# A change to a kernel

A Trainium2 kernel in Tile for eight cores. Each change is traced through the code before it is run; then its result is given, and at the end why.

## The inputs

From the reference program:

~~~python
kernel_name = 'mk_vit_tower_d1_tok_img768_r4_5b4ac8'
~~~

The reference program's inputs, by name, type and shape, before any split over the cores:

~~~text
x: bfloat16 [64, 3, 224, 224]
L0_tok_W_lin: bfloat16 [192, 768]
L0_tok_b_lin: bfloat16 [192]
L0_tok_cls_token: bfloat16 [1, 192]
L0_attn_Wq: bfloat16 [192, 192]
L0_attn_bq: bfloat16 [192]
L0_attn_Wk: bfloat16 [192, 192]
L0_attn_bk: bfloat16 [192]
L0_attn_Wv: bfloat16 [192, 192]
L0_attn_bv: bfloat16 [192]
L0_ffn_posembed: bfloat16 [16, 192]
L0_ffn_pos_w: bfloat16 [192, 192]
L0_ffn_pos_b: bfloat16 [192]
L0_ffn_gate_w: bfloat16 [192, 192]
L0_ffn_gate_b: bfloat16 [192]
L0_ffn_eg_w: bfloat16 [16, 96, 192]
L0_ffn_eu_w: bfloat16 [16, 96, 192]
L0_ffn_ed_w: bfloat16 [16, 192, 192]
L0_ffn_sg_w: bfloat16 [192, 384]
L0_ffn_su_w: bfloat16 [192, 384]
L0_ffn_sd_w: bfloat16 [384, 192]
L0_ffn_ln_g: bfloat16 [192]
L0_ffn_ln_b: bfloat16 [192]
L0_ffn_m1_w: bfloat16 [192, 192]
L0_ffn_m1_b: bfloat16 [192]
L0_ffn_m2_w: bfloat16 [192, 192]
L0_ffn_m2_b: bfloat16 [192]
~~~

## The kernel

This version passes the check below.

~~~python
import math
import concourse.bass as bass
import concourse.tile as tile
from concourse import mybir
from concourse.masks import make_identity
F32 = mybir.dt.float32
BF = mybir.dt.bfloat16
I32 = mybir.dt.int32
I16 = mybir.dt.int16
ALU = mybir.AluOpType
ACT = mybir.ActivationFunctionType
D = 192
C = 96
NIMG = 8
TOK = 197
T = NIMG * TOK
NT = T // 128
REM = T - NT * 128
E = 16
NLB = E * REM // 128
L0 = REM
PB = 11
HMAX = 13.9
HSTEP = HMAX / (1 << (PB - 1))
KMID = float(1 << 19)
KHALF = 519000.0
MAGIC = 12582912.0
GSHARE = 0.25
KBUFS = 3
XBUFS = 1
def input_shard_spec():
    return {"x": (("core_a", "core_b", "hbm"), None, None, None)}
def _stages(n, keep):
    st = []
    p = 1
    while p < n:
        k = p
        while k >= 1:
            prs = []
            for x in range(n):
                if k == p:
                    ok = (x // k) % 2 == 0
                else:
                    q = x % (2 * p)
                    ok = (q // k) % 2 == 1 and q + k < 2 * p
                if ok and x + k < n:
                    prs.append(x)
            moves = []
            prs = [x for x in prs if x // (2 * p) * 2 * p + p < n]
            if 2 * p > n:
                if k == p // 2:
                    moves = [x for x in prs if x >= keep]
                    prs = [x for x in prs if x < keep]
                elif k == p:
                    prs = [x for x in prs if x < n - p]
                else:
                    prs = [x for x in prs if x + k < n - (p - keep)]
            if prs:
                st.append((k, prs, moves))
            k //= 2
        p *= 2
    live = set(range(keep))
    res = []
    for k, prs, moves in reversed(st):
        both, mx, mn = [], [], []
        after = set(live)
        moves = [x for x in moves if x in live]
        live -= set(moves)
        mvsrc = {x + k for x in moves}
        for x in prs:
            a, b = x in live, (x + k) in live
            if a and b:
                both.append(x)
            elif a:
                mx.append(x)
            elif b:
                mn.append(x)
        for x in both + mx + mn:
            live.add(x)
            live.add(x + k)
        live |= mvsrc
        wrote = set(both) | set(mx) | {x + k for x in both + mn} | set(moves)
        res.append((k, both, mx, mn, sorted(after - wrote), moves))
    return res[::-1]
def _groups(xs):
    xs = sorted(xs)
    runs = []
    for x in xs:
        if runs and runs[-1][0] + runs[-1][1] == x:
            runs[-1][1] += 1
        else:
            runs.append([x, 1])
    def fold(items):
        out = []
        i = 0
        while i < len(items):
            x0, key = items[i]
            n, step = 1, 0
            j = i + 1
            while j < len(items) and items[j][1] == key:
                d = items[j][0] - items[j - 1][0]
                if n == 1:
                    step = d
                elif d != step:
                    break
                n += 1
                j += 1
            out.append((x0, (n, step if n > 1 else 0, key)))
            i = j
        return out
    l1 = fold([(x, r) for x, r in runs])
    l2 = fold(l1)
    res = []
    for x0, (no, so, (nm, sm, r)) in l2:
        res.append((x0, no, so, nm, sm, r))
    return res
STAGES = _stages(D, C)
def _split(both, share):
    n = len(both)
    want = int(n * share + 0.5)
    if want == 0:
        return n
    best = None
    for g in range(max(1, want * 3 // 4), min(n, want * 5 // 4 + 1) + 1):
        cost = len(_groups(both[:n - g])) * 69 + len(_groups(both[n - g:])) * 140 + abs(g - want) * 16
        if best is None or cost < best[0]:
            best = (cost, n - g)
    return best[1]
def _wires(t, g, b, shift=0):
    x0, no, so, nm, sm, r = g
    ap = [list(t.ap[0])]
    if no > 1:
        ap.append([so * b, no])
    if nm > 1:
        ap.append([sm * b, nm])
    ap.append([1, r * b])
    return bass.AP(t.tensor, t.offset + (x0 + shift) * b, ap)
def _plan(share):
    res = []
    for k, both, mx, mn, cp, mv in STAGES:
        nd = _split(both, share) if share > 0 else len(both)
        res.append((k, _groups(both + mx), _groups(both[:nd] + mn), _groups(both[nd:]), _groups(cp), _groups(mv)))
    return res
PLANS = {s: _plan(s) for s in (0.0, GSHARE)}
NST = len(STAGES)
def kernel(tc, ins, outs):
    nc = tc.nc
    out = outs[0]
    from contextlib import ExitStack
    with ExitStack() as es:
        cp = es.enter_context(tc.sbuf_pool(name="const", bufs=1))
        wk = es.enter_context(tc.sbuf_pool(name="work", bufs=2))
        pp = es.enter_context(tc.psum_pool(name="ps", bufs=1))
        def ps(tag, shape, dt=F32, bufs=1):
            return pp.tile(shape, dt, name=tag, tag=tag, bufs=bufs)
        pre_es = ExitStack()
        pre = pre_es.enter_context(tc.sbuf_pool(name="pre", bufs=1))
        ident = cp.tile([128, 128], BF, name="ident")
        make_identity(nc, ident[:])
        identf = cp.tile([128, 128], F32, name="identf")
        nc.vector.tensor_copy(out=identf[:], in_=ident[:])
        def load(name, shape, src, eng=None, dt=BF, pool=None):
            t = (pool or cp).tile(shape, dt, name=name)
            (eng or nc.sync).dma_start(out=t[:], in_=src)
            return t
        kc = "(c p) f -> p c f"
        wl_nat = load("wl_nat", [C, 2, 768], ins["L0_tok_W_lin"].rearrange(kc, p=C), pool=pre)
        wkn = load("wkn", [C, 2, D], ins["L0_attn_Wk"].rearrange(kc, p=C), nc.scalar, pool=pre)
        wvn = load("wvn", [C, 2, D], ins["L0_attn_Wv"].rearrange(kc, p=C), nc.scalar, pool=pre)
        wq1b = pre.tile([C, 2, D + 1], BF, name="wq1b")
        nc.scalar.dma_start(out=wq1b[:, :, 0:D], in_=ins["L0_attn_Wq"].rearrange(kc, p=C))
        with nc.allow_non_contiguous_dma(reason="bias column"):
            nc.scalar.dma_start(out=wq1b[:, :, D:D + 1], in_=ins["L0_attn_bq"].rearrange("(c p o) -> p c o", p=C, o=1))
        wq1 = cp.tile([C, 2, D + 1], F32, name="wq1")
        nc.gpsimd.tensor_copy(out=wq1[:], in_=wq1b[:])
        bc = cp.tile([33, D], BF, name="bc")
        nc.vector.memset(bc[:], 0.0)
        nc.sync.dma_start(out=bc[0:1, :], in_=ins["L0_tok_b_lin"].rearrange("(o f) -> o f", o=1))
        nc.sync.dma_start(out=bc[32:33, :], in_=ins["L0_tok_cls_token"][:, :])
        aux = cp.tile([33, 99], BF, name="aux")
        nc.vector.memset(aux[:], 0.0)
        nc.vector.memset(aux[0:1, 1:99], 1.0)
        nc.vector.memset(aux[32:33, 0:1], 1.0)
        wkvT = cp.tile([C + 1, 2, 2 * D], F32, name="wkvT")
        bkv = pre.tile([C + 1, 2 * D], BF, name="bkv")
        nc.sync.dma_start(out=bkv[C:C + 1, 0:D], in_=ins["L0_attn_bk"].rearrange("(o f) -> o f", o=1))
        nc.sync.dma_start(out=bkv[C:C + 1, D:2 * D], in_=ins["L0_attn_bv"].rearrange("(o f) -> o f", o=1))
        nc.vector.tensor_copy(out=wkvT[C:C + 1, 1, :], in_=bkv[C:C + 1, :])
        wT = cp.tile([C, 8, D], BF, name="wT")
        for c in range(2):
            p = ps("pa", [C, 8, C], BF, 3)
            v = wl_nat[:, c, :].rearrange("p (cs h s) -> p s h cs", h=2, s=8)
            wl_r = pre.tile([C, 8, 2, 48], BF, name="wl_r", bufs=2)
            for h in range(2):
                nc.vector.tensor_copy(out=wl_r[:, :, h, :], in_=v[:, :, h, :])
            for s in range(8):
                nc.tensor.transpose(p[:, s, :], wl_r[:, s, :, :].rearrange("p h c -> p (h c)"), ident[0:C, 0:C])
            nc.vector.tensor_copy(out=wT[:, :, c * C:(c + 1) * C], in_=p[:])
        for wi, wn in enumerate((wkn, wvn)):
            p = ps("pa", [C, 2, D], BF, 3)
            for dc in range(2):
                for ec in range(2):
                    nc.tensor.transpose(p[:, dc, ec * C:(ec + 1) * C], wn[:, ec, dc * C:(dc + 1) * C], ident[0:C, 0:C])
            nc.vector.tensor_copy(out=wkvT[0:C, :, wi * D:(wi + 1) * D], in_=p[:])
        posb = pre.tile([1, D], BF, name="posb")
        nc.scalar.dma_start(out=posb[:], in_=ins["L0_ffn_pos_b"].rearrange("(o f) -> o f", o=1))
        pemb = load("pemb", [E, D], ins["L0_ffn_posembed"][:, :], nc.scalar, pool=pre)
        posw = load("posw", [C, 2, D], ins["L0_ffn_pos_w"].rearrange(kc, p=C), nc.scalar, pool=pre)
        gatew = load("gatew", [C, 2, D], ins["L0_ffn_gate_w"].rearrange(kc, p=C), nc.scalar)
        ones1 = cp.tile([1, 128], BF, name="ones1")
        nc.vector.memset(ones1[:], 1.0)
        p = ps("pa", [C, 2, E], BF, 3)
        for c in range(2):
            nc.tensor.transpose(p[:, c, :], pemb[:, c * C:(c + 1) * C], ident[0:E, 0:E])
        pembT = pre.tile([C, 2, E], BF, name="pembT")
        nc.vector.tensor_copy(out=pembT[:], in_=p[:])
        pl = ps("pa", [E, D], F32, 3)
        for c in range(2):
            nc.tensor.matmul(pl[:], pembT[:, c, :], posw[:, c, :], start=(c == 0), stop=False)
        nc.tensor.matmul(pl[:], ones1[0:1, 0:E], posb[:], start=False, stop=True)
        pmx = pre.tile([E, 1], F32, name="pmx")
        nc.vector.reduce_max(pmx[:], pl[:], axis=mybir.AxisListType.X)
        nc.vector.tensor_scalar(out=pmx[:], in0=pmx[:], scalar1=-1.0, scalar2=None, op0=ALU.mult)
        pe = pre.tile([E, D], F32, name="pe")
        psm = pre.tile([E, 1], F32, name="psm")
        nc.scalar.activation(pe[:], pl[:], ACT.Exp, bias=pmx[:], accum_out=psm[:])
        nc.vector.reciprocal(psm[:], psm[:])
        nc.vector.tensor_scalar(out=pe[:], in0=pe[:], scalar1=psm[:], scalar2=None, op0=ALU.mult)
        pt = ps("pa", [C, 2, E], F32, 3)
        for c in range(2):
            nc.tensor.transpose(pt[:, c, :], pe[:, c * C:(c + 1) * C], identf[0:E, 0:E])
        peT = cp.tile([C, 2, E], F32, name="peT")
        nc.vector.tensor_copy(out=peT[:], in_=pt[:])
        gbr = pre.tile([1, D], BF, name="gbr")
        nc.scalar.dma_start(out=gbr[:], in_=ins["L0_ffn_gate_b"].rearrange("(o f) -> o f", o=1))
        gm = pre.tile([C, 1], F32, name="gm")
        nc.vector.tensor_reduce(gm[:], gatew[:].rearrange("p c f -> p (c f)"), axis=mybir.AxisListType.X, op=ALU.max, apply_absolute_value=True)
        gmT = ps("pa", [1, C], F32, 3)
        nc.tensor.transpose(gmT[:], gm[:], identf[0:C, 0:C])
        g1 = pre.tile([1, 2], F32, name="g1")
        nc.vector.tensor_reduce(g1[:, 0:1], gmT[:], axis=mybir.AxisListType.X, op=ALU.max)
        nc.vector.tensor_reduce(g1[:, 1:2], gbr[:], axis=mybir.AxisListType.X, op=ALU.max, apply_absolute_value=True)
        nc.vector.scalar_tensor_tensor(out=g1[:, 0:1], in0=g1[:, 0:1], scalar=HMAX, in1=g1[:, 1:2], op0=ALU.mult, op1=ALU.add)
        nc.vector.tensor_scalar(out=g1[:, 0:1], in0=g1[:, 0:1], scalar1=1.0 / KHALF, scalar2=1e-20, op0=ALU.mult, op1=ALU.max)
        onesf = pre.tile([1, 128], F32, name="onesf")
        nc.vector.memset(onesf[:], 1.0)
        gpb = ps("pa", [128, 1], F32, 3)
        nc.tensor.matmul(gpb[:], onesf[:], g1[:, 0:1], start=True, stop=True)
        isc = cp.tile([128, 1], F32, name="isc")
        nc.vector.tensor_scalar(out=isc[:], in0=gpb[:], scalar1=1.0 / (1 << PB), scalar2=None, op0=ALU.mult)
        ks = pre.tile([128, 1], F32, name="ks")
        nc.vector.reciprocal(ks[:], gpb[:])
        nc.vector.tensor_scalar(out=peT[:], in0=peT[:], scalar1=ks[0:C, :], scalar2=None, op0=ALU.mult)
        magic = cp.tile([1, 2 * D], BF, name="magic")
        nc.vector.memset(magic[:], MAGIC)
        brow = pre.tile([1, D], F32, name="brow")
        nc.vector.tensor_scalar(out=brow[:], in0=gbr[:], scalar1=ks[0:1, :], scalar2=KMID, op0=ALU.mult, op1=ALU.add)
        gw = cp.tile([C + 1, 2, E, D], F32, name="gw")
        for c in range(2):
            nc.vector.tensor_tensor(
                out=gw[0:C, c, :, :],
                in0=gatew[:, c, :].unsqueeze(1).broadcast_to([C, E, D]),
                in1=peT[:, c, :].unsqueeze(2).broadcast_to([C, E, D]),
                op=ALU.mult,
            )
        for e in range(E):
            nc.scalar.dma_start(out=gw[C:C + 1, 1, e, :], in_=brow[:])
        gf = cp.tile([C + 1, 2, D], F32, name="gf")
        nc.gpsimd.tensor_copy(out=gf[0:C, :, :], in_=gatew[:])
        nc.scalar.dma_start(out=gf[C:C + 1, 1, :], in_=brow[:])
        egw = load("egw", [C, E, D], ins["L0_ffn_eg_w"].rearrange("e p f -> p e f"))
        euw = load("euw", [C, E, D], ins["L0_ffn_eu_w"].rearrange("e p f -> p e f"))
        edw = cp.tile([C, 2, E, D], BF, name="edw")
        for c in range(2):
            nc.sync.dma_start(out=edw[:, c, :, :], in_=ins["L0_ffn_ed_w"][:, c * C:(c + 1) * C, :].rearrange("e p f -> p e f"))
        sgw = load("sgw", [C, 2, 2 * D], ins["L0_ffn_sg_w"].rearrange(kc, p=C))
        suw = load("suw", [C, 2, 2 * D], ins["L0_ffn_su_w"].rearrange(kc, p=C))
        sdw = load("sdw", [C, 4, D], ins["L0_ffn_sd_w"].rearrange(kc, p=C))
        m1w = load("m1w", [C, 2, D], ins["L0_ffn_m1_w"].rearrange(kc, p=C), pool=pre)
        m2w = cp.tile([C + 1, 2, D], BF, name="m2w")
        nc.sync.dma_start(out=m2w[0:C, :, :], in_=ins["L0_ffn_m2_w"].rearrange(kc, p=C))
        nc.sync.dma_start(out=m2w[C:C + 1, 1, :], in_=ins["L0_ffn_m2_b"].rearrange("(o f) -> o f", o=1))
        lng = cp.tile([C, 2], BF, name="lng")
        lnb = cp.tile([C, 2], BF, name="lnb")
        m1b = cp.tile([C, 2], BF, name="m1b")
        with nc.allow_non_contiguous_dma(reason="per-feature vectors"):
            nc.sync.dma_start(out=lng[:], in_=ins["L0_ffn_ln_g"].rearrange("(c p) -> p c", p=C))
            nc.sync.dma_start(out=lnb[:], in_=ins["L0_ffn_ln_b"].rearrange("(c p) -> p c", p=C))
            nc.sync.dma_start(out=m1b[:], in_=ins["L0_ffn_m1_b"].rearrange("(c p) -> p c", p=C))
        m1g = cp.tile([C, 2, D], BF, name="m1g")
        for c in range(2):
            nc.vector.tensor_scalar(out=m1g[:, c, :], in0=m1w[:, c, :], scalar1=lng[:, c:c + 1], scalar2=None, op0=ALU.mult)
        m1bias = cp.tile([C, 2], F32, name="m1bias")
        pb = ps("pa", [C, 2], F32, 3)
        for mc in range(2):
            for c in range(2):
                nc.tensor.matmul(pb[:, mc:mc + 1], m1w[:, c, mc * C:(mc + 1) * C], lnb[:, c:c + 1], start=(c == 0), stop=(c == 1))
        nc.vector.tensor_tensor(out=m1bias[:], in0=pb[:], in1=m1b[:], op=ALU.add)
        nhalf = cp.tile([128, 1], F32, name="nhalf")
        nc.vector.memset(nhalf[:], -0.5)
        def ln_stats(src, m, eps):
            st = wk.tile([128, 6], F32, name="st", bufs=4)
            mv = wk.tile([128, 2], F32, name="mv", bufs=4)
            rs = wk.tile([128, 1], F32, name="rs", bufs=4)
            nb = wk.tile([128, 1], F32, name="nb", bufs=4)
            nc.vector.bn_stats(st[0:m, :], src)
            nc.vector.bn_aggr(mv[0:m, :], st[0:m, :])
            nc.gpsimd.tensor_scalar(out=rs[0:m, :], in0=mv[0:m, 1:2], scalar1=eps, scalar2=None, op0=ALU.add)
            nc.gpsimd.tensor_tensor(out=rs[0:m, :], in0=rs[0:m, :], in1=nhalf[0:m, :], op=ALU.pow)
            nc.vector.scalar_tensor_tensor(out=nb[0:m, :], in0=mv[0:m, 0:1], scalar=-1.0, in1=rs[0:m, :], op0=ALU.mult, op1=ALU.mult)
            return rs, nb
        pre_es.close()
        sp = es.enter_context(tc.sbuf_pool(name="sort", bufs=1))
        x = ins["x"]
        isq = 1.0 / math.sqrt(D)
        hnTs, codes, h2s, hbs, K0s, KFs = {}, {}, {}, {}, {}, {}
        def rows_of(t):
            return REM if t < 0 else 128
        def pieces(g0, m):
            res = []
            a = g0
            while a < g0 + m:
                if a < L0:
                    t, c, e = -1, a, L0
                else:
                    t = (a - L0) // 128
                    c, e = (a - L0) % 128, L0 + (t + 1) * 128
                e = min(e, g0 + m)
                res.append((t, c, a - g0, e - a))
                a = e
            return res
        def slot(t):
            if t not in hnTs:
                nr = rows_of(t)
                sfx = "L" if t < 0 else ""
                nb = 1 if t < 0 else 4
                hnTs[t] = wk.tile([C + 1, 2, nr], F32, name="hnT" + sfx, bufs=nb)
                nc.gpsimd.memset(hnTs[t][C:C + 1, 1, :], 1.0)
                codes[t] = wk.tile([nr, D], I32, name="code" + sfx, bufs=nb)
                h2s[t] = wk.tile([nr, D], F32, name="h2t" + sfx, bufs=1 if t < 0 else 6)
        Xs = {}
        def loadx(n):
            X = wk.tile([C, 16 + 14 * 224], BF, name="X", bufs=XBUFS)
            Xs[n] = X
            nc.gpsimd.memset(X[:, 0:16], 0.0)
            for c in range(3):
                src = x[n, c, :, :].rearrange("(pi si) w -> si pi w", si=16)
                nc.sync.dma_start(out=X[c * 16:c * 16 + 16, 16:].rearrange("p (a w) -> p a w", w=224), in_=src)
                nc.sync.dma_start(
                    out=X[48 + c * 16:64 + c * 16, 16:].rearrange("p (a w) -> p a w", w=224)[:, :, 0:216],
                    in_=src[:, :, 8:224],
                )
        def image(n):
            if n not in Xs:
                loadx(n)
                yield
            X = Xs[n]
            xnT = wk.tile([C + 1, 2, TOK], F32, name="xnT", bufs=1)
            nc.gpsimd.memset(xnT[C:C + 1, 1, :], 1.0)
            hps = [ps("h", [99, D], F32, 2) for _ in range(2)]
            kvs = []
            for k in range(2):
                m = 99 - k
                t0 = 99 * k
                hp = hps[k]
                nc.tensor.matmul(hp[0:m, :], aux[:, k:99], bc[:], start=True, stop=False)
                for s in range(8):
                    o = s + 16 * t0
                    nc.tensor.matmul(hp[0:m, :], X[:, o:o + 16 * (m - 1) + 1:16], wT[:, s, :], start=False, stop=(s == 7))
            yield
            if n + 1 < NIMG and XBUFS > 1:
                loadx(n + 1)
            for k in range(2):
                m = 99 - k
                t0 = 99 * k
                hp = hps[k]
                rs, nb = ln_stats(hp[0:m, :], m, 1e-5)
                yield
                xn = wk.tile([99, D], F32, name="xn", bufs=2)
                nc.scalar.activation(xn[0:m, :], hp[0:m, :], ACT.Identity, bias=nb[0:m, :], scale=rs[0:m, :])
                yield
                tp = ps("pa", [C, 2, 100], F32, 3)
                for c in range(2):
                    nc.tensor.transpose(tp[:, c, 0:m], xn[0:m, c * C:(c + 1) * C], identf[0:m, 0:m])
                yield
                nc.scalar.copy(xnT[0:C, :, t0:t0 + m], tp[:, :, 0:m])
                yield
                kp = ps("pa", [99, 2 * D], F32, 3)
                nc.tensor.matmul(kp[0:m, :], xnT[0:C, 0, t0:t0 + m], wkvT[0:C, 0, :], start=True, stop=False)
                nc.tensor.matmul(kp[0:m, :], xnT[0:C + 1, 1, t0:t0 + m], wkvT[:, 1, :], start=False, stop=True)
                yield
                kv = wk.tile([99, 2 * D], F32, name="kv", bufs=2)
                nc.scalar.copy(kv[0:m, :], kp[0:m, :])
                kvs.append(kv)
            yield
            KV = ps("pa", [C, 2, D], F32, 3)
            for ec in range(2):
                for k in range(2):
                    m = 99 - k
                    nc.tensor.matmul(KV[:, ec, :], kvs[k][0:m, ec * C:(ec + 1) * C], kvs[k][0:m, D:2 * D], start=(k == 0), stop=(k == 1))
            yield
            KVs = wk.tile([C, 2, D], F32, name="KVs", bufs=1)
            nc.scalar.activation(KVs[:], KV[:], ACT.Copy, scale=isq)
            yield
            Mp = ps("pa", [C + 1, 2, D], F32, 3)
            for dc in range(2):
                for ec in range(2):
                    nc.tensor.matmul(Mp[0:C + dc, dc, :], wq1[:, ec, dc * C:dc * C + C + dc], KVs[:, ec, :], start=(ec == 0), stop=(ec == 1))
            yield
            M = wk.tile([C + 1, 2, D], F32, name="M", bufs=1)
            nc.scalar.copy(M[0:C, 0, :], Mp[0:C, 0, :])
            nc.scalar.copy(M[:, 1, :], Mp[:, 1, :])
            yield
            for k in range(2):
                m = 99 - k
                t0 = 99 * k
                hp = hps[k]
                nc.tensor.matmul(hp[0:m, :], xnT[0:C, 0, t0:t0 + m], M[0:C, 0, :], start=False, stop=False, skip_group_check=True)
                nc.tensor.matmul(hp[0:m, :], xnT[:, 1, t0:t0 + m], M[:, 1, :], start=False, stop=True, skip_group_check=True)
            yield
            for k in range(2):
                m = 99 - k
                t0 = 99 * k
                hp = hps[k]
                g0 = n * TOK + t0
                pcs = pieces(g0, m)
                for t, c, o, l in pcs:
                    slot(t)
                rs, nb = ln_stats(hp[0:m, :], m, 1e-5)
                yield
                hn = wk.tile([99, D], F32, name="hn", bufs=2)
                nc.scalar.activation(hn[0:m, :], hp[0:m, :], ACT.Identity, bias=nb[0:m, :], scale=rs[0:m, :])
                h2 = wk.tile([99, D], F32, name="h2", bufs=2)
                nc.scalar.copy(h2[0:m, :], hp[0:m, :])
                yield
                cd = wk.tile([99, D], I32, name="cd", bufs=2)
                nc.scalar.activation(cd[0:m, :], hn[0:m, :], ACT.Copy, scale=1.0 / HSTEP, bias=float(1 << (PB - 1)))
                tp = ps("pa", [C, 2, 100], F32, 3)
                for c in range(2):
                    nc.tensor.transpose(tp[:, c, 0:m], hn[0:m, c * C:(c + 1) * C], identf[0:m, 0:m])
                yield
                for t, c, o, l in pcs:
                    nc.scalar.copy(hnTs[t][0:C, :, c:c + l], tp[:, :, o:o + l])
                    nc.sync.dma_start(out=codes[t][c:c + l, :], in_=cd[o:o + l, :])
                    nc.sync.dma_start(out=h2s[t][c:c + l, :], in_=h2[o:o + l, :])
                yield
        def kgen(t):
            left = t < 0
            hnT = hnTs[t]
            nr = rows_of(t)
            hb = wk.tile([C, 2, 128], BF, name="hb", bufs=4)
            nc.gpsimd.tensor_copy(out=hb[:, :, 0:nr], in_=hnT[0:C, :, :])
            hbs[t] = hb
            yield
            if left:
                K = sp.tile([128, D, NLB], I32, name="KL", bufs=3)
                K0s[t] = K
                lt = sp.tile([128, D * E], F32, name="K", bufs=KBUFS)
                lT = lt[0:C + 1, 0:2 * E * REM].rearrange("p (c e r) -> p c e r", c=2, e=E)
                lrow = lt[:, 1280:1280 + NLB * D].bitcast(I32).rearrange("p (j d) -> p j d", j=NLB)
                for c in range(2):
                    nc.vector.tensor_tensor(
                        out=lT[0:C, c, :, :],
                        in0=hnT[0:C, c, :].unsqueeze(1).broadcast_to([C, E, REM]),
                        in1=peT[:, c, :].unsqueeze(2).broadcast_to([C, E, REM]),
                        op=ALU.mult,
                    )
                nc.gpsimd.memset(lT[C:C + 1, 1, :, :], 1.0)
                for i in range(E):
                    a = i * REM
                    while a < (i + 1) * REM:
                        b = min((i + 1) * REM, (a // 128 + 1) * 128)
                        nc.sync.dma_start(out=lrow[a % 128:a % 128 + b - a, a // 128, :], in_=codes[t][a - i * REM:b - i * REM, :])
                        a = b
                yield
                for j in range(NLB):
                    kp = ps("pa", [128, 2, D], F32, 3)
                    cc = slice(j * 128, j * 128 + 128)
                    l0 = lT[0:C, 0, :, :].rearrange("p e r -> p (e r)")[:, cc]
                    l1 = lT[:, 1, :, :].rearrange("p e r -> p (e r)")[:, cc]
                    nc.tensor.matmul(kp[:, 0, :], l0, gf[0:C, 0, :], start=True, stop=False)
                    nc.tensor.matmul(kp[:, 0, :], l1, gf[:, 1, :], start=False, stop=False)
                    nc.tensor.matmul(kp[:, 0, :], ones1[:], magic[:, 0:D], start=False, stop=True)
                    nc.vector.scalar_tensor_tensor(
                        out=K[:, :, j], in0=kp[:, 0, :].bitcast(I32), scalar=PB, in1=lrow[:, j, :],
                        op0=ALU.logical_shift_left, op1=ALU.bitwise_or)
                    yield
                return
            K = sp.tile([128, D, E], I32, name="K0", bufs=1)
            K0s[t] = K
            prev = None
            for i in range(0, E + 2, 2):
                if i < E:
                    kp = ps("pa", [128, 2, D], F32, 3)
                    nc.tensor.matmul(kp[:], hnT[0:C, 0, :], gw[0:C, 0, i:i + 2, :], start=True, stop=False)
                    nc.tensor.matmul(kp[:], hnT[:, 1, :], gw[:, 1, i:i + 2, :], start=False, stop=False)
                    nc.tensor.matmul(kp[:], ones1[:], magic[:], start=False, stop=True)
                if prev is not None:
                    j, pk = prev
                    cb = codes[t][:].unsqueeze(2).broadcast_to([128, D, 2])
                    pv = pk[:].rearrange("p b w -> p w b")
                    if t <= 0:
                        nc.vector.scalar_tensor_tensor(
                            out=K[:, :, j:j + 2], in0=pk[:].bitcast(I32).rearrange("p b w -> p w b"), scalar=PB, in1=cb,
                            op0=ALU.logical_shift_left, op1=ALU.bitwise_or)
                    else:
                        nc.scalar.activation(K[:, :, j:j + 2], pv, ACT.Copy, scale=float(1 << PB), bias=-MAGIC * (1 << PB))
                        nc.gpsimd.tensor_tensor(out=K[:, :, j:j + 2], in0=K[:, :, j:j + 2], in1=cb, op=ALU.add)
                prev = (i, kp)
                yield
        def sort(t, share):
            left = t < 0
            B = NLB if left else E
            src = K0s.pop(t)
            for si in range(NST):
                k, gmx, gmn, ggp, gcp, gmv = PLANS[share()][si]
                if si == NST - 1:
                    dst = sp.tile([128, C, B], I32, name="KFL" if left else "KF", bufs=1)
                elif left:
                    dst = sp.tile([128, D, B], I32, name="KL", bufs=3)
                else:
                    dst = sp.tile([128, D, B], I32, name="K", bufs=KBUFS)
                sf = src[:].bitcast(F32)
                df = dst[:].bitcast(F32)
                si_, di_ = src[:], dst[:]
                for g in ggp:
                    nc.gpsimd.tensor_tensor(out=_wires(di_, g, B, k), in0=_wires(si_, g, B), in1=_wires(si_, g, B, k), op=ALU.add)
                for g in gmx:
                    nc.vector.tensor_tensor(out=_wires(df, g, B), in0=_wires(sf, g, B), in1=_wires(sf, g, B, k), op=ALU.max)
                for g in gcp:
                    nc.scalar.copy(_wires(df, g, B), _wires(sf, g, B))
                for g in gmv:
                    nc.scalar.copy(_wires(df, g, B), _wires(sf, g, B, k))
                for g in gmn:
                    nc.vector.tensor_tensor(out=_wires(df, g, B, k), in0=_wires(sf, g, B), in1=_wires(sf, g, B, k), op=ALU.min)
                for g in ggp:
                    o = _wires(di_, g, B, k)
                    nc.gpsimd.tensor_tensor(out=o, in0=o, in1=_wires(di_, g, B), op=ALU.subtract)
                src = dst
                if si == NST - 1:
                    KFs[t] = dst
                yield
        def post(t):
            left = t < 0
            B = NLB if left else E
            nrow = rows_of(t)
            cols = slice(0, L0) if left else slice(L0 + t * 128, L0 + t * 128 + 128)
            KF = KFs.pop(t)
            hb = hbs.pop(t)
            nk = wk.tile([128, E], F32, name="nk")
            nc.gpsimd.tensor_scalar(out=nk[:, 0:B], in0=KF[:, 0, :], scalar1=isc[:], scalar2=-1.0, op0=ALU.mult, op1=ALU.mult)
            yield
            ex = wk.tile([128, C, E], BF, name="ex", bufs=1)
            hq = wk.tile([128, C, E], BF, name="hq", bufs=1)
            sm = wk.tile([128, E], F32, name="sm")
            rb = wk.tile([128, E], BF, name="rb")
            for b in range(B):
                nc.scalar.activation(ex[:, :, b], KF[:, :, b], ACT.Exp, bias=nk[:, b:b + 1], scale=isc[:], accum_out=sm[:, b:b + 1])
                if b % 4 == 3:
                    yield
            nc.vector.tensor_scalar(out=KF[:], in0=KF[:], scalar1=(1 << PB) - 1, scalar2=None, op0=ALU.bitwise_and)
            nc.vector.reciprocal(sm[:, 0:B], sm[:, 0:B])
            nc.vector.tensor_copy(out=rb[:, 0:B], in_=sm[:, 0:B])
            yield
            nc.scalar.activation(hq[:, :, 0:B], KF[:], ACT.Copy, scale=HSTEP, bias=-HSTEP * (1 << (PB - 1)))
            nc.vector.tensor_tensor(out=ex[:, :, 0:B], in0=ex[:, :, 0:B], in1=rb[:, 0:B].unsqueeze(1).broadcast_to([128, C, B]), op=ALU.mult)
            yield
            for i in range(4):
                w4 = slice(24 * i, 24 * i + 24)
                nc.gpsimd.tensor_tensor(out=ex[:, w4, 0:B], in0=ex[:, w4, 0:B], in1=hq[:, w4, 0:B], op=ALU.mult)
                yield
            uT = wk.tile([C, E * 128], BF, name="uT", bufs=1)
            for b0 in range(0, B, 8):
                w = min(8, B - b0)
                tp = ps("w", [C, 8, 128], BF, 2)
                for j in range(w):
                    nc.tensor.transpose(tp[:, j, :], ex[:, :, b0 + j], ident[:])
                yield
                nc.scalar.copy(uT[:, b0 * 128:(b0 + w) * 128], tp[:, 0:w, :].rearrange("p a b -> p (a b)"))
            y = ps("y", [128, D], F32, 1)
            sa = wk.tile([C, 4, 128], BF, name="sa", bufs=1)
            su = wk.tile([C, 4, 128], BF, name="su", bufs=1)
            for wi, ww in enumerate((sgw, suw)):
                sps = ps("w", [C, 4, 128], F32, 2)
                for mc in range(4):
                    for c in range(2):
                        nc.tensor.matmul(sps[:, mc, 0:nrow], ww[:, c, mc * C:(mc + 1) * C], hb[:, c, 0:nrow], start=(c == 0), stop=(c == 1))
                yield
                nc.scalar.activation((sa, su)[wi][:, :, 0:nrow], sps[:, :, 0:nrow], (ACT.Silu, ACT.Copy)[wi])
            nc.gpsimd.tensor_tensor(out=sa[:, :, 0:nrow], in0=sa[:, :, 0:nrow], in1=su[:, :, 0:nrow], op=ALU.mult)
            yield
            for mc in range(4):
                nc.tensor.matmul(y[0:nrow, :], sa[:, mc, 0:nrow], sdw[:, mc, :], start=(mc == 0), stop=False)
            gps, avs = {}, {}
            for e in range(E + 2):
                if e < E:
                    gp = ps("w", [C, 4, 128], F32, 2)
                    for wi, ww in enumerate((egw, euw)):
                        for mc in range(2):
                            nc.tensor.matmul(gp[:, 2 * wi + mc, 0:nrow], ww[:, e, mc * C:(mc + 1) * C], uT[:, e * nrow:(e + 1) * nrow], start=True, stop=True)
                    gps[e] = gp
                if 1 <= e <= E:
                    gp = gps.pop(e - 1)
                    sg = wk.tile([C, 2, 128], BF, name="sg", bufs=2)
                    uu = wk.tile([C, 2, 128], BF, name="uu", bufs=2)
                    nc.scalar.activation(sg[:, :, 0:nrow], gp[:, 0:2, 0:nrow], ACT.Silu)
                    nc.scalar.copy(uu[:, :, 0:nrow], gp[:, 2:4, 0:nrow])
                    av = wk.tile([C, 2, 128], BF, name="av", bufs=3)
                    nc.gpsimd.tensor_tensor(out=av[:, :, 0:nrow], in0=sg[:, :, 0:nrow], in1=uu[:, :, 0:nrow], op=ALU.mult)
                    avs[e - 1] = av
                if e >= 2:
                    av = avs.pop(e - 2)
                    for mc in range(2):
                        nc.tensor.matmul(y[0:nrow, :], av[:, mc, 0:nrow], edw[:, mc, e - 2, :], start=False, stop=(e - 2 == E - 1 and mc == 1))
                yield
            rs, nb = ln_stats(y[0:nrow, :], nrow, 1e-6)
            yield
            z = wk.tile([128, D], BF, name="z", bufs=1)
            nc.scalar.activation(z[0:nrow, :], y[0:nrow, :], ACT.Identity, bias=nb[0:nrow, :], scale=rs[0:nrow, :])
            yield
            tp = ps("w", [C, 2, 128], BF, 2)
            for c in range(2):
                nc.tensor.transpose(tp[:, c, 0:nrow], z[0:nrow, c * C:(c + 1) * C], ident[0:nrow, 0:nrow])
            yield
            zT = wk.tile([C, 2, 128], BF, name="zT", bufs=1)
            nc.scalar.copy(zT[:, :, 0:nrow], tp[:, :, 0:nrow])
            yield
            mp = ps("w", [C, 2, 128], F32, 2)
            sT = wk.tile([C + 1, 2, 128], BF, name="sT", bufs=1)
            nc.gpsimd.memset(sT[C:C + 1, 1, :], 1.0)
            for mc in range(2):
                for c in range(2):
                    nc.tensor.matmul(mp[:, mc, 0:nrow], m1g[:, c, mc * C:(mc + 1) * C], zT[:, c, 0:nrow], start=(c == 0), stop=(c == 1))
            yield
            for mc in range(2):
                nc.scalar.activation(sT[0:C, mc, 0:nrow], mp[:, mc, 0:nrow], ACT.Silu, bias=m1bias[:, mc:mc + 1])
            yield
            op = ps("w", [128, D], F32, 2)
            nc.tensor.matmul(op[0:nrow, :], sT[0:C, 0, 0:nrow], m2w[0:C, 0, :], start=True, stop=False)
            nc.tensor.matmul(op[0:nrow, :], sT[:, 1, 0:nrow], m2w[:, 1, :], start=False, stop=True)
            yield
            ob = wk.tile([128, D], BF, name="ob")
            nc.vector.tensor_tensor(out=ob[0:nrow, :], in0=op[0:nrow, :], in1=h2s[t][:], op=ALU.add)
            yield
            every = wk.tile([128, 8, D], BF, name="every", bufs=1)
            with tc.collective(replica_groups=[list(range(8))], shared_outs=[every[0:nrow]], sems=1) as cc:
                (recv,) = cc.sems
                cc.remote_dma_broadcast_einops(every[0:nrow], ob[0:nrow, :], remote_sem=recv, repeat="R p f -> S p R f")
                cc.wait_inc(recv, 16, acquire=[every[0:nrow]])
            of = out[:, :, :].rearrange("(r n) t f -> r (n t) f", r=8)
            nc.sync.dma_start(out=of[:, cols, :].rearrange("r p f -> p r f"), in_=every[0:nrow])
            yield
        done_img = [0]
        def prep(t):
            need = -(-(L0 + (t + 1) * 128) // TOK)
            while done_img[0] < need:
                n = done_img[0]
                done_img[0] += 1
                yield from image(n)
            yield from kgen(t)
        def drain(g):
            if g is not None:
                for _ in g:
                    pass
        def step(g, n):
            for _ in range(n):
                if g is None:
                    return None
                try:
                    next(g)
                except StopIteration:
                    return None
            return g
        active = {}
        posts = []
        share = lambda: GSHARE if len(active) > 1 else 0.0
        loadx(0)
        drain(prep(-1))
        active[-1] = sort(-1, lambda: 0.0)
        drain(prep(0))
        active[0] = sort(0, share)
        nxt = 1
        prg = prep(1)
        half = NST // 2
        sl = 0
        while active or posts:
            sl += 1
            if nxt < NT and (sl % half == 0):
                drain(prg)
                active[nxt] = sort(nxt, share)
                nxt += 1
                prg = prep(nxt) if nxt < NT else None
            for t in list(active):
                if step(active[t], 1) is None:
                    pass
                if t in KFs:
                    drain(active.pop(t))
                    posts.append(post(t))
            prg = step(prg, 2)
            if posts:
                n = 3 if len(posts) == 1 else 6
                if step(posts[0], n) is None:
                    posts.pop(0)
~~~

## The check

Each version is built for the chip and then run in the instruction-level simulator with its race detector on. The run must end, and the outputs must be finite and agree with the reference within bounds. A version can fail by a data race, a semaphore race, a deadlock, NaN or inf, wrong values, a read of memory that it has not written, or a refusal by the build. The simulator fills memory that was never written with NaN and refuses most reads of bytes that still belong to an earlier tile. Tile gives a tile its slot at its first write; tiles of one tag take their slots in the order in which the code first writes them, while other ready work may be reordered; a deadlock over slots is found when the kernel is built.

## Change 1, to the kernel above

~~~diff
--- before.py
+++ after.py
@@ -26,7 +26,7 @@
 KHALF = 519000.0
 MAGIC = 12582912.0
 GSHARE = 0.25
-KBUFS = 3
+KBUFS = 4
 XBUFS = 1
 def input_shard_spec():
     return {"x": (("core_a", "core_b", "hbm"), None, None, None)}
@@ -448,7 +448,7 @@
             left = t < 0
             hnT = hnTs[t]
             nr = rows_of(t)
-            hb = wk.tile([C, 2, 128], BF, name="hb", bufs=4)
+            hb = wk.tile([C, 2, 128], BF, name="hb", bufs=6)
             nc.gpsimd.tensor_copy(out=hb[:, :, 0:nr], in_=hnT[0:C, :, :])
             hbs[t] = hb
             yield
@@ -683,6 +683,8 @@
         prg = prep(1)
         half = NST // 2
         sl = 0
+        ET = mybir.EngineType
+        es.enter_context(tc.manual_schedule(engines={ET.PE, ET.Activation, ET.DVE, ET.Pool}))
         while active or posts:
             sl += 1
             if nxt < NT and (sl % half == 0):
~~~

### Trace

1. Hunks in order.
 - `KBUFS = 3` to 4: tag `K` in pool `sort`, used by `lt` in `kgen(-1)` and by each full tile's intermediate `dst`.
 - `hb` `bufs=4` to 6: tag `hb`, written in `kgen`, read in `post`.
 - `tc.manual_schedule(engines={PE, Activation, DVE, Pool})`, entered after `prep(-1)` and `prep(0)`: the issue order of those four queues. SP is not in the set. Shapes, indices, banks and semaphores in the text are unchanged.

2. Space in bytes per partition, each slot rounded up to 32. T = 1576, NT = 12, REM = 40, NLB = 5.
 - Const: `gw` 24576, `edw` 12288, `egw` and `euw` 12288, `wkvT` and `wT` 6144, the `s*w` weights 4608, `wq1` 1568, `gf` 1536, the rest about 5000; in all about 68030.
 - Work: `hnT` 4096+320, codes 3072+768, `h2t` 4608+768, `X` 6304, `xnT` 1600, `xn`/`hn`/`h2`/`cd` 6144, `kv` 3072, `KVs`/`M` 3072, `hb` 6·512 = 3072, `ex`/`hq` 6144, `uT` 4096, `every` 3072, the remainder about 8640; in all about 58850.
 - Sort: `KL` 11520, `K` 4·12288 = 49152, `K0` 12288, `KF` 6144, `KFL` 1920; in all 81024.
 - Sum about 207900. The Trainium skill's SBUF page gives about 208 KiB usable, 212992. About 5000 bytes remain, and `pre` is closed before `sort` opens. It fits.

3. Does fixed order leave a slot waiting on a later instruction of the same queue? That needs a tag whose new tile is written, in code order, before the last use of the tile it displaces. First the clock: phases p = 1..128 give 1+2+...+8 = 36 stages, so `half` = 18. Sorts -1 and 0 finish at sl 36. Sort t ≥ 1 starts at 18t and finishes at 18t+35.

4. Tag `K`. With sorts t and t+1 interleaved, live tiles are src(t), src(t+1) and one new dst: three. At sl 36 sorts 0, 1 and 2 are all active, but sort 0 goes to `KF` and frees its src before sort 1 writes, and sort 2 reads `K0`. Four slots cover it.

5. `K0`, one slot. `active[t]` takes its first stage before `prg = step(prg, 2)` in the same sl, so `K0` of t is read before `kgen(t+1)` writes. `KF`, one slot: KF(0) is written at sl 36; its last read is the `hq` activation.

6. Posts. A full post has about 43 yields. post(-1) runs sl 36–42 at n=6; post(0) 43–55, n rising to 6 when post(1) arrives at 53; post(1) 56–70; post(2) 71–85; then post(j) ends near 18j+49. KF(0) is released near sl 45, before KF(1) at 53. Later KFs keep the same distance.

7. `h2t`, six slots, is the tight one: the filling DMA is on SP, but a stuck DMA would hold `h2`, and a later copy on Activation could block the post.
 - `prep(5)` starts at sl 72, finishes image 4 and reaches token 984, slot 7. Slots 6 and 7 need `h2s[0]` and `h2s[1]` read: done at 55 and 70.
 - `prep(8)` starts at 126 and reaches slot 10, needing post(4): done near 121.
 - `prep(10)` starts at 162 and reaches slot 11, needing post(5): near 139.
 No wait points forward.

8. `hb`, six slots: hb(t) displaces hb(t-6), whose post is long over. `hnT` and `code`, four slots: `prep(t)` opens at most t+2, needing `kgen(t-2)`, already emitted.

9. PSUM. `w`, two slots: gp(e+1) is written before gp(e) is read, then gp(e) is consumed before gp(e+2); exactly two, and only `posts[0]` is stepped. `pa`, three: only the single prep uses it, with at most two live. `h`: both banks belong to one image. `y`: one post. `av`: two live of three.

10. Small shared tags `rs`, `nb`, `st`, `mv` have four slots; one image and one post hold at most one `rs`/`nb` pair each across a yield. `ex`, `uT`, `every` belong to the one running post.

11. Pool now meets the `every` collective in code order. Every core runs the same code, so broadcasts come in the same order, and each `every` is sent out by `nc.sync` before the next post. The lowering of `wait_inc` is not printed.

12. Data dependences stay tracked by Tile; order within a queue removes none of its waits, and no operand changes, so races and values do not move.

13. Weighing: no fault found. The riskiest place is the fixed order over `h2t` and `w`; it is closed by `n = 3 if len(posts) == 1 else 6`, which finishes each post before its slot is wanted, and by `gps.pop(e - 1)`. What remains is the thin space margin and the unseen collective. Forecast: it should pass.

Verdict before the run: it passes the check (chance of passing: 77 in 100).

### Result

The version passed the check.

## Why change 1 passed

A near version deadlocked:

~~~text
concourse.bass_interp.DeadlockException: Deadlock detected!
Tile hb_1537 (needed by I-1538, InstTensorCopy from kernel.py::452) is waiting for a slot of tag 'hb' (without tag= or offset=, a tile's tag is its name) of pool 'work' (bufs=4); all of that tag's slots are held by hb_1379, hb_443, hb_495, hb_850.
If the tiles on a line above must be live at the same time, raise bufs= for their tag or give some of them another tag.
Core 0, ins I-1545, InstTensorScalarPtr from kernel.py::551 deadlocked waiting for instruction I-1538, InstTensorCopy from kernel.py::452 to start in instruction I-1545
[cut]
~~~

From that version to this one:

~~~diff
--- before.py
+++ after.py
@@ -27,5 +27,5 @@
 MAGIC = 12582912.0
 GSHARE = 0.25
-KBUFS = 3
+KBUFS = 4
 XBUFS = 1
 def input_shard_spec():
@@ -449,5 +449,5 @@
             hnT = hnTs[t]
             nr = rows_of(t)
-            hb = wk.tile([C, 2, 128], BF, name="hb", bufs=4)
+            hb = wk.tile([C, 2, 128], BF, name="hb", bufs=6)
             nc.gpsimd.tensor_copy(out=hb[:, :, 0:nr], in_=hnT[0:C, :, :])
             hbs[t] = hb
~~~

The place where the near version broke is tag `hb`: the code writes a fifth tile before the first is read by a post.

Tiles -1 and 0 are copied before the loop, and tiles 1 and 2 by sl 18 and 36. At sl 36 `post(-1)` and `post(0)` are only appended. Then `prg = step(prg, 2)` starts `prep(3)`. Its need is ceil(552/197) = 3 images, already made for tile 2, so it goes straight to the `hb` copy. `step(posts[0], n)` comes after that. Five tiles are live: -1, 0, 1, 2 and 3.

In the near version, `bufs=4` left `hb_1537` waiting on `hb_443`, `hb_495`, `hb_850` and `hb_1379`, which are tiles -1, 0, 1 and 2, the only ones written earlier in code order. The message puts I-1545, an InstTensorScalarPtr, behind I-1538. Counted on from line 452, line 551 is the `nk` instruction, also on `nc.gpsimd`; the first one issued after the copy of tile 3 opens `post(-1)`. With Pool in manual order it could not pass the stuck copy, so the post that would free a slot never started.

The rule, from the task text and the message, is that a tile takes its slot at its first write and must wait while every slot of its tag is held. `bufs=6` removes that wait. In code order five slots suffice, since hb(4) comes after sl 54 and hb(-1) is last read before sl 42 (five: not run). The starting kernel keeps `bufs=4` without the manual schedule, so Pool work could be reordered there. `KBUFS` is not in the message: at most three `K` tiles are live in code order.

On a chip. No chip run of this version is shown, and a pass in the simulator leaves that open.

The trace in hindsight. The forecast was right. Step 8 decided it, but on the coarse ground that hb(t) displaces hb(t-6), "whose post is long over". That is true: `prep(5)` starts at sl 72 and post(-1) ends at 42. It did not find sl 36, where five tiles are live before any post instruction. Step 7 calls `h2t` "the tight one", and step 13 ranks `h2t` and `w` riskiest. For this version that is fair: near sl 84 `h2t` holds six live tiles of six, h2(2) to h2(7); at its fullest `w` holds two of two, and `hb` holds five of six, at sl 36. What both steps missed is the place where the near version broke, `hb`, which is closed by `bufs=6` and not by `n = 3 if len(posts) == 1 else 6`, since that line acts only after hb(3) has been written. In step 6, "Later KFs keep the same distance" is inexact: the gap grows from 8 sl for KF(0) to 13 for KF(1) and 16 for KF(2), on the safe side. The other counts hold: 43 yields in a full post, and about 207900 bytes against about 208 KiB. The pass settles the doubt about space, and in the simulator the collective that step 11 left open.

To carry over. When a manual schedule fixes the order of the engines, count for each tag the tiles whose first write precedes, in code order, the last read of the oldest one, especially where a prepare step needs no new image and runs straight to its write. That count, not the average overlap, must fit `bufs` where, as with `hb` here, the work that would free a slot stands behind the waiting write in a fixed queue.
